# A change to a kernel

A Trainium2 kernel in raw Bass. Each change is traced through the code before it is run; then its result is given, and at the end why.

## The inputs

The reference program's inputs, by name, type and shape:

~~~text
x: float32 [4, 1024, 512]
ctx_768: float32 [4, 1024, 384]
L0_xattn_Wq: float32 [512, 1024]
L0_xattn_Wk: float32 [384, 1024]
L0_xattn_Wv: float32 [384, 1024]
L0_xattn_Wo: float32 [1024, 512]
L0_xattn_bo: float32 [512]
L0_xattn_gamma: float32 [512]
L0_xattn_beta: float32 [512]
L1_xattn_norm_w: float32 [512]
L1_xattn_wq: float32 [512, 512]
L1_xattn_wkv: float32 [384, 1024]
L1_xattn_wout: float32 [512, 512]
~~~

## The kernel

This version passes the check below. Parts that the changes do not touch are left out, as marked.

~~~python
from contextlib import ExitStack
import numpy as np
import concourse.bass as bass
from concourse import mybir
F32 = mybir.dt.float32
F32R = mybir.dt.float32r
F16 = mybir.dt.float16
ALU = mybir.AluOpType
ACT = mybir.ActivationFunctionType
AX = mybir.AxisListType
B, S, D, DC = 4, 1024, 512, 384
P = 128
TT = S // P
HALF = 512
HT = HALF // P
XC, CC = D // P, DC // P
HEADS = 16
D0, D1 = 64, D // HEADS
G0, G1 = P // D0, P // D1
TURNS0, TURNS1 = HEADS // G0, HEADS // G1
KT = S // P
LN_EPS = RMS_EPS = 1e-5
L2_EPS = 1e-12
QK_SCALE = 64.0
RING = 8
BANKS = 3
C_RING = 2
TURN = [(b, l, p) for b in range(B) for l in (0, 1) for p in range((TURNS0, TURNS1)[l])]
N_TURNS = len(TURN)
HEADS_OF = [(G0, G1)[l] for _, l, _ in TURN]
WIDTH_OF = [(D0, D1)[l] for _, l, _ in TURN]
UNITS_OF = [g // 2 for g in HEADS_OF]
ORDER = ((0, 0), (0, 1), (1, 0), (1, 1), (2, 0), (2, 1), (3, 0), (3, 1), (4, 0), (4, 1), (5, 0), (5, 1),
         (6, 0), (7, 0), (6, 1), (7, 1), (8, 0), (9, 0), (8, 1), (9, 1), (10, 0), (10, 1), (11, 0), (11, 1))
HALVES = [(b * (TURNS0 + TURNS1) + t, n) for b in range(B) for t, n in ORDER]
HALF_NO = {half: i + 1 for i, half in enumerate(HALVES)}
def first_turn(b, l):
    return TURN.index((b, l, 0))
class Entry:
    def __init__(self, kind, t, i=0):
        self.kind, self.t, self.i = kind, t, i
        self.full = self.act = self.dve = self.high = self.rope = None
        self.banks, self.before = (), ()
        self.cols = P
WORK = ("R", "T", "q", "k", "v", "kr", "qr", "kT", "qT", "den", "den_end", "out", "ct", "xt")
ACT_FREES = ("T", "v", "den", "ct", "xt")
HIGHS = ("q", "k", "kT", "qT")
def E(kind, t, *which):
    return [Entry(kind, t, i) for i in (which or (0,))]
def rowmaxes(t, half):
    return [Entry("R", t, (half, n, qt)) for n in range(2) for qt in range(HT)]
def transposed(l, b, half, *cs):
    return [Entry("xt", (b, l), (c, half)) for c in cs]
def context(b, *ts):
    s = []
    for t in ts:
        s += E("ct", b, t)
        if b > 0 and t + C_RING < TT:
            s += E("load_c", b, t + C_RING)
    return s
class Step:
    def __init__(self, t=None, n=None, kts=(), late=False):
        self.t, self.n, self.kts, self.late = t, n, kts, late
        self.first, self.early, self.fill, self.rest = [], [], [], []
def layer0_beside(b, p, n, t):
    nx, ah = t + 1, t + 2
    if p < 6:
        if n == 0:
            return [E("T", t, 1) + (E("k", nx, 1) if p == 0 and b > 0 else []), E("q", nx, 1), E("v", nx, 0), E("v", nx, 1)]
        return [E("T", nx, 0), E("q", ah, 0), E("k", ah, 0), E("k", ah, 1)]
    t6, t7, t8, t9 = (b * (TURNS0 + TURNS1) + i for i in (6, 7, 8, 9))
    return {(6, 0): [E("T", t6, 1), E("q", t7, 1), E("v", t7, 0), E("v", t7, 1) + E("T", t7, 0)],
            (7, 0): [[], E("kr", t8, 0), E("kr", t8, 1), []],
            (6, 1): [E("T", t7, 1), [], [], E("kT", t8, 0, 1) + E("norm_a", (b, 1), 0) + E("kr", t9, 0)],
            (7, 1): [E("norm_b", (b, 1), 0) + E("v", t8, 0) + transposed(1, b, 0, 0, 1, 2, 3) + E("qr", t8, 0),
                     E("v", t8, 1) + E("kr", t9, 1), E("qT", t8, 0), []]}[p, n]
def layer1_beside(b, p, n):
    t8, t9, t10, t11, t12, t13 = (b * (TURNS0 + TURNS1) + i for i in range(8, 14))
    s = {(0, 0): [E("qr", t9, 0), E("v", t9, 0), [], E("v", t9, 1), E("kT", t9, 0), E("kT", t9, 1),
                  E("qT", t9, 0) + E("norm_a", (b, 1), 1), E("norm_b", (b, 1), 1)],
         (1, 0): [transposed(1, b, 1, 0, 1), transposed(1, b, 1, 2, 3), E("qr", t8, 1), E("kr", t10, 0), [], E("qT", t8, 1),
                  E("qr", t9, 1), []],
         (0, 1): [E("kr", t10, 1), [], [], E("qT", t9, 1) + E("qr", t10, 0), [], [], E("qr", t10, 1), []],
         (1, 1): [E("v", t10, 0), [], E("v", t10, 1), E("kT", t10, 0, 1), E("kr", t11, 0), E("qT", t10, 0), [], []],
         (2, 0): [E("qT", t10, 1) + E("kr", t11, 1), E("v", t11, 0), [], E("v", t11, 1), E("qr", t11, 0), E("kT", t11, 0),
                  E("kT", t11, 1), []],
         (2, 1): [E("qr", t11, 1), [], [], E("qT", t11, 0), [], E("qT", t11, 1), [], []],
         (3, 0): [[] for _ in range(8)],
         (3, 1): [[] for _ in range(8)]}[p, n]
    more = ()
    if b < B - 1:
        more = {(1, 0): ((1, E("load_x", b + 1, 0, 1) + E("load_c", b + 1, *range(C_RING))),),
                (0, 1): ((4, E("norm_a", (b + 1, 0), 0)), (5, E("norm_b", (b + 1, 0), 0))),
                (1, 1): ((6, E("norm_a", (b + 1, 0), 1)), (7, E("norm_b", (b + 1, 0), 1))),
                (2, 0): ((4, context(b + 1, 0)), (5, context(b + 1, 1)), (6, context(b + 1, 2)), (7, context(b + 1, 3))),
                (2, 1): ((1, context(b + 1, 4)), (2, context(b + 1, 5)), (3, context(b + 1, 6)), (4, context(b + 1, 7)),
                         (6, transposed(0, b + 1, 0, 0, 1)), (7, transposed(0, b + 1, 0, 2, 3))),
                (3, 0): ((0, E("k", t12, 0)), (1, E("k", t12, 1)), (2, E("q", t12, 0)), (3, transposed(0, b + 1, 1, 0, 1)),
                         (4, transposed(0, b + 1, 1, 2, 3)), (6, E("q", t12, 1))),
                (3, 1): ((0, E("v", t12, 0)), (2, E("v", t12, 1)), (4, E("T", t12, 0)), (7, E("k", t13, 0) + E("q", t13, 0))),
                }.get((p, n), ())
    for at, entries in more:
        s[at] += entries
    return s
def maxima_beside(t, n):
    b, l, p = TURN[t]
    if l == 1:
        if p < TURNS1 - 1 or b == B - 1:
            return [[]] * 8
        r = rowmaxes(t + 1, 0) + rowmaxes(t + 1, 1)
        ends = (0, 0, 0, 0, 1, 2, 3, 4, 5, 6, 7, 8, 9, 10, 12, 14, 16)
        return [r[ends[8 * n + i]:ends[8 * n + i + 1]] for i in range(8)]
    for_turn, half = {(6, 0): (t + 1, 0), (7, 0): (t, 1)}.get((p, n), (t + 1, n))
    if p > 5 and n == 1:
        return [[]] * 4
    r = rowmaxes(for_turn, half)
    return [r[2 * i:2 * i + 2] for i in range(4)]
def add_results(half, t, n, beside):
    b, l, p = TURN[t]
    outs = [Entry("out", t, n * HT + i) for i in range(HT)]
    if len(half) == 8:
        beside[0] += E("den", t, n)
        half[2].early += E("recip", t, n)
        half[4].early += E("norm_o", t, n)
        each = 2 if (l, p) == (0, TURNS0 - 1) else 1
        for i in range(HT // each):
            beside[4 + i][:0] = outs[i * each:(i + 1) * each]
        if (l, p) == (1, TURNS1 - 1) and n == 0 and b < B - 1:
            beside[7] += E("swap", b + 1, 0)
        return
    beside[0][:0] = E("den", t, n)
    half[1].early += E("recip", t, n)
    half[2].early += E("norm_o", t, n)
    if l == 1:
        beside[2][:0] = outs[0:2]
        beside[3][:0] = outs[2:4] + E("swap", b + 1, 1)
    elif (p, n) == (7, 0):
        beside[2][:0] = outs[0:2]
        beside[3][:0] = outs[2:4]
    else:
        beside[2][:0] = outs[0:1]
        beside[3][:0] = outs[1:2]
def make_plan():
    first = Step()
    r = rowmaxes(0, 0) + rowmaxes(0, 1)
    for i, e in enumerate(r):
        e.banks = (BANKS + i % 2 * 2, BANKS + i % 2 * 2 + 1)
    first.fill = (context(0, 0, 1, 2, 3) + E("norm_a", (0, 0), 0) + E("norm_b", (0, 0), 0) + E("k", 0, 0)
                  + transposed(0, 0, 0, 0, 1, 2, 3) + E("q", 0, 0) + E("norm_a", (0, 0), 1) + context(0, 4, 5, 6, 7)
                  + E("k", 0, 1) + E("norm_b", (0, 0), 1))
# ... lines 151 to 154 left out
    first.late = True
    steps = [first]
    for j, (t, n) in enumerate(HALVES):
        b, l, p = TURN[t]
        n_steps = 8 if l else 4
        beside = layer1_beside(b, p, n) if l else layer0_beside(b, p, n, t)
        maxima = maxima_beside(t, n)
        per = KT // n_steps
        half = [Step(t, n, tuple(range(i * per, i * per + per))) for i in range(n_steps)]
        half[-1].late = (l, p, n) == (0, 6, 0)
        if j > 0:
            add_results(half, *HALVES[j - 1], beside)
        if j > 1 and TURN[HALVES[j - 1][0]][1] == 0:
            t0, n0 = HALVES[j - 2]
            if TURN[t0][1] == 0 and (TURN[t0][2], n0) != (7, 0):
                for i in range(2):
                    beside[i] = E("out", t0, n0 * HT + 2 + i) + beside[i]
        for i, st in enumerate(half):
            st.first, st.rest = maxima[i][:-1], maxima[i][-1:]
            st.fill = beside[i]
        if (l, p, n) == (0, 6, 0):
            st.fill = st.fill[:1] + st.rest + st.fill[1:]
            st.rest = []
        steps += half
    end = Step()
    t = N_TURNS - 1
    end.fill = E("den_end", t, 1) + E("norm_o", t, 1) + E("out", t, 4, 5, 6, 7)
# ... lines 182 to 188 left out
PLAN = make_plan()
def in_order(st):
    return st.first + st.early + st.fill + st.rest
def on_vector(st):
    at = max([n for n, e in enumerate(st.fill) if e.kind in WORK], default=0)
    if st.rest and st.fill and st.fill[at].kind in HIGHS:
        return st.first + st.early, st.fill[:at] + st.rest + st.fill[at:]
    return st.first + st.early, st.fill + st.rest
def number():
    items = {}
    last = [None] * (BANKS + 4)
    n = {"full": 0, "act": 0, "dve": 0, "high": 0, "rope": 0}
    for st in PLAN:
        lasts = [e for e in st.fill if e.kind in WORK][-1:]
        for e in in_order(st):
            items[e.kind, e.t, e.i] = e
            if st.t is not None:
                e.cols = WIDTH_OF[st.t]
            if e.kind not in WORK:
                continue
            if e.kind == "R":
                e.banks = e.banks or (0, 1)
            else:
                free = range(BANKS)
                if st.rest:
                    free = (2,) if e in lasts else (0, 1)
                e.banks = (min(free, key=lambda b: (last[b].full if last[b] else 0, b)),)
            e.before = list({last[b].full: last[b] for b in e.banks if last[b]}.values())
            n["full"] += 1
            e.full = n["full"]
            if e.kind in ACT_FREES:
                n["act"] += 1
                e.act = n["act"]
            if e.kind in HIGHS:
                n["high"] += 1
                e.high = n["high"]
            if e.kind in ("kr", "qr"):
                n["rope"] += 1
                e.rope = n["rope"]
            for b in e.banks:
                last[b] = e
        for part in on_vector(st):
            for e in part:
                if e.kind in WORK and e.kind not in ACT_FREES:
                    n["dve"] += 1
                    e.dve = n["dve"]
    return items
ITEM = number()
UNIT = [(t, n, kt, u) for t, n in HALVES for kt in range(KT) for u in range(UNITS_OF[t])]
UNIT_NO = {unit: i for i, unit in enumerate(UNIT)}
ADD_NO = {}
# ... lines 240 to 242 left out
def half_no(t, n):
    return HALF_NO[t, n]
def buffer_of(t, n):
    return HALF_NO[t, n] % 2
def block_no(t, n, kt):
    return (half_no(t, n) - 1) * KT + kt + 1
def adds_after(t, n, kt, u):
    return ADD_NO[t, n, max(kt, 1), u]
def turn0_no(t):
    b, _, p = TURN[t]
    return b * TURNS0 + p
def norm_no(which, half):
    b, l = which
    return 4 * b + 2 * l + half + 1
def build(nc, rows, x, ctx_in, wq0, wk0, wv0, wo0, bo, gamma, beta, norm_w, wq1, wkv1, wout1,
          cos_t, sin_t, ident_t, out):
    kv1 = wkv1.rearrange("(c p) n -> p c n", p=P)
    WEIGHTS = ({"q": wq0.rearrange("(c p) n -> p c n", p=P), "k": wk0.rearrange("(c p) n -> p c n", p=P),
# ... lines 261 to 265 left out
    out_rows = out.rearrange("b (t p) d -> b p t d", p=P)
    def tokens(half):
        return slice(half * HALF, (half + 1) * HALF)
    def tile(t):
        return slice(t * P, (t + 1) * P)
    def tiles_of(half):
        return slice(half * HT, (half + 1) * HT)
    with ExitStack() as ctx:
        def sb(name, shape, dt=F32, scope=ctx):
            return scope.enter_context(nc.sbuf_tensor(name, shape, dt))
        def sem(name):
            return ctx.enter_context(nc.semaphore(name))
# ... lines 278 to 294 left out
        hT = sb("hT", [P, XC, S])
        cT = sb("cT", [P, CC, S])
        wq = [sb(f"wq{i}", [P, XC, P]) for i in range(2)]
        wk = [sb(f"wk{i}", [P, CC, P]) for i in range(2)]
        wv = [sb(f"wv{i}", [P, CC, P]) for i in range(2)]
# ... lines 300 to 311 left out
        raw = [sb(f"raw_{n}", [P, TT, G1, D1]) for n in ("k", "q")]
        turned = [sb(f"turned{i}", [P, HT, G1, D1]) for i in range(2)]
        squares = [sb(f"squares{i}", [P, HT * G1, D1]) for i in range(2)]
        sumsq = [sb(f"sumsq{i}", [P, HT * G1]) for i in range(2)]
# ... lines 316 to 327 left out
        scores = ctx.enter_context(nc.psum_tensor("scores", [P, 4, HALF], F32))
        o_acc = ctx.enter_context(nc.psum_tensor("o_acc", [P, HALF], F32))
        work = ctx.enter_context(nc.psum_tensor("work", [P, BANKS, HALF], F32))
# ... lines 331 to 341 left out
        w_in = {(n, i): sem(f"w{n}_in{i}") for n in ("q", "k", "v", "o") for i in range(2)}
# ... lines 343 to 351 left out
        dve_freed = sem("dve_freed")
# ... lines 353 to 365 left out
        squares_ok = sem("squares_ok")
        sum_step = sem("sum_step")
        sumsq_ok = sem("sumsq_ok")
        turn_step = sem("turn_step")
        scaled_ok = sem("scaled_ok")
        block = ctx.enter_context(nc.Block())
        def unit_slot(t, n, kt, u):
            return UNIT_NO[t, n, kt, u] % RING
        def unit_banks(t, n, kt, u):
            first = 2 * (UNIT_NO[t, n, kt, u] % 2)
            return slice(first, first + 2)
        def wait_freed(eng, e):
            if e.act is not None:
                eng.wait_ge(act_freed, e.act)
            else:
                eng.wait_ge(dve_freed, e.dve)
        def context_tile(b, t):
            if b == 0:
                return first_c[:, t, :], c_in[t * C_RING // TT], 16
            return c_ring[:, t % C_RING, :], c_in[t % C_RING], 16 * ((b - 1) * TT // C_RING + t // C_RING + 2)
        def maxima_banks(e):
            return work[:, 0:2, :] if e.banks[0] < BANKS else scores[:, e.banks[0] - BANKS:e.banks[1] - BANKS + 1, :]
# ... lines 388 to 405 left out
            def load_weights(t, n):
                b, l, p = TURN[t]
                kinds = {"q": ("q", "qr"), "k": ("k", "kr"), "v": ("v",), "o": ("out",)}[n]
                if t >= 2:
                    sp.wait_ge(work_full, max(e.full for e in ITEM.values() if e.t == t - 2 and e.kind in kinds))
                if n == "o":
                    src, dst = WEIGHTS[l]["o"][p * P:(p + 1) * P, :], wo[t % 2][:, :]
                else:
                    src, dst = WEIGHTS[l][n][:, :, p * P:(p + 1) * P], {"q": wq, "k": wk, "v": wv}[n][t % 2][:, :, :]
                sp.dma_start(dst, src).then_inc(w_in[n, t % 2], 16)
            def load_x(b, half):
                if b > 0:
                    sp.wait_ge(work_full, ITEM["xt", (b - 1, 1), (XC - 1, half)].full)
                sp.dma_start(stage[:, tiles_of(half), :], x_rows[b, :, tiles_of(half), :]).then_inc(x_in[half], 16)
            def load_context(b, t):
                if t >= C_RING:
                    sp.wait_ge(work_full, ITEM["ct", b, t - C_RING].full)
                elif b > 1:
                    sp.wait_ge(work_full, ITEM["ct", b - 1, TT - C_RING + t].full)
                dst, done, _ = context_tile(b, t)
                sp.dma_start(dst, c_rows[b, :, t, :]).then_inc(done, 16)
            def load_resid(b, half):
                sp.dma_start(resid[:, tiles_of(half), :], x_rows[b, :, tiles_of(half), :]).then_inc(resid_in[half], 16)
            def store(b, half):
                sp.wait_ge(dve_freed, ITEM["out", first_turn(b, 1) + TURNS1 - 1, half * HT + HT - 1].dve)
                sp.dma_start(out_rows[b, :, tiles_of(half), :], resid[:, tiles_of(half), :]).then_inc(stored[half], 16)
            def send_sums(t, n):
                g, d, no = HEADS_OF[t], WIDTH_OF[t], half_no(t, n)
                sp.wait_ge(act_freed, ITEM["den", t, n].act)
                sp.dma_start(rows[0, 0:g, tokens(n)], sums[0:(g - 1) * d + 1:d, :]).then_inc(den_out, 16)
                sp.wait_ge(den_out, 16 * no)
                sp.wait_ge(recip_ok, no - 1)
                with nc.allow_non_contiguous_dma("runs of four sums"):
                    sp.dma_start(den_t[:, 0:g, :], rows[0, 0:g, tokens(n)].rearrange("h (p j) -> p h j", j=HT)).then_inc(den_in, 16)
            def send_recips(t, n):
                g, no = HEADS_OF[t], half_no(t, n)
                sp.wait_ge(recip_ok, no)
                with nc.allow_non_contiguous_dma("runs of four reciprocals"):
                    sp.dma_start(rows[1, 0:g, tokens(n)].rearrange("h (p j) -> p h j", j=HT), recip_t[:, 0:g, :]).then_inc(recip_out, 16)
                sp.wait_ge(recip_out, 16 * no)
                sp.wait_ge(o_norm_ok, no - 1)
                for h in range(G1):
                    row = h * g // G1
                    sp.dma_start(recip[h * D1:(h + 1) * D1, :], rows[1, row:row + 1, tokens(n)].to_broadcast([D1, HALF])).then_inc(recip_in, 16)
            def entry(e):
                if e.kind == "den":
                    send_sums(e.t, e.i)
                elif e.kind == "recip":
                    send_recips(e.t, e.i)
                elif e.kind in ("load_q", "load_k", "load_v", "load_o"):
                    load_weights(e.t, e.kind[-1])
                elif e.kind == "load_c":
                    load_context(e.t, e.i)
                elif e.kind == "load_x":
                    load_x(e.t, e.i)
                elif e.kind == "swap":
                    store(e.t - 1, e.i)
                    sp.wait_ge(stored[e.i], 16 * e.t)
                    load_resid(e.t, e.i)
# ... lines 465 to 490 left out
        def _(pe):
            def claim(e):
                for before in e.before:
                    wait_freed(pe, before)
            def columns(e):
                return [slice(c, c + e.cols) for c in range(0, P, e.cols)]
            def part(t, r):
                return slice(t * P + r.start, t * P + r.stop)
            def rowmax(e):
                half, n, qt = e.i
                claim(e)
                pe.wait_ge(high_ok, ITEM["k", e.t, n].high)
                pe.wait_ge(high_ok, ITEM["q", e.t, half].high)
                par = e.t % 2
                for h in range(G0):
                    r = slice(h * D0, (h + 1) * D0)
                    mm = pe.matmul(maxima_banks(e)[:, h, :], high[0, "q", par][r, tile(half * HT + qt)], high[0, "k", par][r, tokens(n)],
                                   start=True, stop=True)
                mm.then_inc(work_full, 1)
            def scored(t, n, kt):
                par, l = t % 2, TURN[t][1]
                if kt == 0:
                    if l == 0:
                        wait_freed(pe, ITEM["k", t, 0])
                        wait_freed(pe, ITEM["q", t, n])
                        wait_freed(pe, ITEM["T", t, n])
                    else:
                        wait_freed(pe, ITEM["kT", t, 0])
                        wait_freed(pe, ITEM["qT", t, n])
                if kt == KT // 2:
                    wait_freed(pe, ITEM["k" if l == 0 else "kT", t, 1])
                kh, kl, qh, ql = high[l, "k", par], low[l, "k", par], high[l, "q", par], low[l, "q", par]
                if (t, n, kt) == (0, 0, 0):
                    wait_freed(pe, ITEM["R", 0, (1, 1, HT - 1)])
                units = [UNIT_NO[t, n, kt, u] for u in range(UNITS_OF[t])]
                if units[-1] >= 2:
# ... lines 527 to 533 left out
                for i, (kk, qq) in enumerate(products):
                    for h in range(g):
# ... lines 536 to 538 left out
                        if i == len(products) - 1 and h % 2 == 1:
                            mm.then_inc(scores_ok, 1)
            def attend(t, n, kt):
                par, g, d = t % 2, HEADS_OF[t], WIDTH_OF[t]
                if kt == 0 and half_no(t, n) > 1:
                    pe.wait_ge(o_copied, half_no(t, n) - 1)
                if n == 0 and kt in (0, KT // 2):
                    wait_freed(pe, ITEM["v", t, 2 * kt // KT])
                pe.wait_ge(exp_ok, UNIT_NO[t, n, kt, UNITS_OF[t] - 1] + 1)
                for h in range(g):
                    mm = pe.matmul(o_acc[h * d:(h + 1) * d, :], v_tok[par][:, kt, h * d:(h + 1) * d],
                                   probs[:, unit_slot(t, n, kt, h // 2), h % 2, :], start=(kt == 0), stop=(kt == KT - 1))
                mm.then_inc(av_ok, 1)
            def entry(e):
                if e.kind not in WORK:
                    return
                claim(e)
                par = e.t % 2 if e.kind not in ("ct", "xt") else None
                w = work[:, e.banks[0], :]
                if e.kind in ("q", "k", "v", "qr", "kr"):
                    pe.wait_ge(w_in[e.kind[0], par], 16 * (e.t // 2 + 1))
                    b, l, p = TURN[e.t]
                    if p == 0:
                        if e.kind in ("k", "v"):
                            wait_freed(pe, ITEM["ct", b, HT * e.i + HT - 1])
                        elif e.kind in ("q", "qr"):
                            wait_freed(pe, ITEM["xt", (b, l), (XC - 1, e.i)])
                    wt = {"k": wk, "q": wq, "v": wv}[e.kind[0]][par]
                    src, n_c = (hT, XC) if e.kind[0] == "q" else (cT, CC)
                    if e.kind in ("q", "k"):
                        for c in range(n_c):
                            for r in columns(e):
                                mm = pe.matmul(w[r, :], wt[:, c, r], src[:, c, tokens(e.i)], start=(c == 0), stop=(c == n_c - 1))
                    else:
                        for j in range(HT):
                            for c in range(n_c):
                                for r in columns(e):
                                    mm = pe.matmul(w[r, tile(j)], src[:, c, part(HT * e.i + j, r)], wt[:, c, :], start=(c == 0), stop=(c == n_c - 1))
                elif e.kind == "T":
                    pe.wait_ge(neg_max_ok, 2 * turn0_no(e.t) + e.i + 1)
                    for j in range(HT):
                        for r in columns(e):
                            mm = pe.matmul(w[r, tile(j)], neg_max[:, j, r], ident[:, :], start=True, stop=True)
                elif e.kind in ("kT", "qT"):
                    which = "kq".index(e.kind[0])
                    pe.wait_ge(scaled_ok, ITEM[e.kind[0] + "r", e.t, e.i].rope)
                    for j in range(HT):
                        mm = pe.transpose(w[:, tile(j)], raw[which][:, HT * e.i + j, :, :].rearrange("p h d -> p (h d)"), ident[:, :])
                elif e.kind in ("den", "den_end"):
                    g, d = HEADS_OF[e.t], WIDTH_OF[e.t]
                    pe.wait_ge(add_ok, ADD_NO[e.t, e.i, KT - 1, UNITS_OF[e.t] - 1])
                    for h in range(g):
                        mm = pe.matmul(w[h * d:(h + 1) * d, :], ones[TURN[e.t][1]][:, 0:d], acc[buffer_of(e.t, e.i)][:, h, :], start=True, stop=True)
                elif e.kind == "out":
                    n = e.i // HT
                    if e.i % HT == 0:
                        pe.wait_ge(o_norm_ok, half_no(e.t, n))
                        pe.wait_ge(w_in["o", par], 16 * (e.t // 2 + 1))
                    for r in columns(e):
                        mm = pe.matmul(w[r, :], o_sum[buffer_of(e.t, n)][:, part(e.i % HT, r)], wo[par][:, :], start=True, stop=True)
                elif e.kind == "ct":
                    src, done, value = context_tile(e.t, e.i)
                    pe.wait_ge(done, value)
                    for c in range(CC):
                        mm = pe.transpose(w[:, tile(c)], src[:, tile(c)], ident[:, :])
                elif e.kind == "xt":
                    c, half = e.i
                    pe.wait_ge(xn_ok, norm_no(e.t, half))
                    for j in range(HT):
                        mm = pe.transpose(w[:, tile(j)], stage[:, HT * half + j, tile(c)], ident[:, :])
                mm.then_inc(work_full, 1)
            pe.wait_ge(ident_in, 16)
            pe.wait_ge(consts_ok, 1)
            run(rowmax, scored, attend, entry)
        @block.scalar
        def _(act):
            def scored(t, n, kt):
                for u in range(UNITS_OF[t]):
                    no = UNIT_NO[t, n, kt, u]
                    if no >= RING:
                        before = UNIT[no - RING]
                        act.wait_ge(av_ok, block_no(*before[:3]))
                        act.wait_ge(add_ok, adds_after(*before))
                    act.wait_ge(scores_ok, no + 1)
                    act.activation(probs[:, no % RING, :, :], scores[:, unit_banks(t, n, kt, u), :], ACT.Exp,
                                   scale=(1.0, float(D1) ** 0.5 / QK_SCALE ** 2)[TURN[t][1]]).then_inc(exp_ok, 1)
            def attended(t, n, kt):
                if kt == KT - 1:
                    act.wait_ge(av_ok, block_no(t, n, kt))
                    act.activation(o_sum[buffer_of(t, n)][:, :], o_acc[:, :], ACT.Copy).then_inc(o_copied, 1)
            def entry(e):
                if e.kind not in WORK or e.kind in ("out", "den_end"):
                    return
                w = work[:, e.banks[0], :]
                par = e.t % 2 if e.kind not in ("ct", "xt") else None
                if e.kind in HIGHS:
                    act.wait_ge(work_full, e.full)
                    act.activation(high[TURN[e.t][1], e.kind[0], par][:, tokens(e.i)], w, ACT.Copy).then_inc(high_ok, 1)
                elif e.kind == "T":
                    act.wait_ge(work_full, e.full)
                    act.activation(shift[par][:, tokens(e.i)], w, ACT.Copy).then_inc(act_freed, 1)
                elif e.kind == "v":
                    act.wait_ge(work_full, e.full)
                    act.activation(v_tok[par][:, tiles_of(e.i), :].rearrange("p t d -> p (t d)"), w, ACT.Copy).then_inc(act_freed, 1)
                elif e.kind in ("kr", "qr"):
                    if e.rope > 2:
                        act.wait_ge(sumsq_ok, e.rope - 2)
                    act.wait_ge(work_full, e.full)
                    act.activation(squares[e.rope % 2][:, :, :].rearrange("p a d -> p (a d)"), w, ACT.Square).then_inc(squares_ok, 1)
                elif e.kind == "den":
                    if half_no(e.t, e.i) > 1:
                        act.wait_ge(den_out, 16 * (half_no(e.t, e.i) - 1))
                    act.wait_ge(work_full, e.full)
                    act.activation(sums[:, :], w, ACT.Copy).then_inc(act_freed, 1)
                elif e.kind == "ct":
                    act.wait_ge(work_full, e.full)
                    act.activation(cT[:, :, tile(e.i)], w[:, 0:DC].rearrange("p (c j) -> p c j", j=P), ACT.Copy).then_inc(act_freed, 1)
                elif e.kind == "xt":
                    c, half = e.i
                    scale, bias = ((affine[:, 0, c:c + 1], affine[:, 1, c:c + 1]), (affine[:, 2, c:c + 1], 0.0))[e.t[1]]
                    act.wait_ge(work_full, e.full)
                    act.activation(hT[:, c, tokens(half)], w, ACT.Identity, scale=scale, bias=bias).then_inc(act_freed, 1)
# ... lines 661 to 663 left out
        def _(dve):
            def rowmax(e):
                half, n, qt = e.i
                if (n, qt) == (0, 0) and (e.t, half) != (0, 0):
                    dve.wait_ge(neg_max_ok, 2 * turn0_no(e.t) + half)
                dve.wait_ge(work_full, e.full)
                dve.tensor_reduce(tile_max[:, qt, :, n:n + 1], maxima_banks(e), AX.X, ALU.max, negate=True).then_inc(dve_freed, 1)
                if (n, qt) == (1, HT - 1):
                    dve.wait_ge(dve_freed, e.dve)
                    dve.tensor_reduce(neg_max[:, :, 0:D0 + 1:D0], tile_max[:, :, :, :], AX.X, ALU.min).then_inc(neg_max_ok, 1)
# ... lines 674 to 688 left out
            def normalize_sums(t, n):
                if (t, n) == HALVES[-1]:
                    dve.wait_ge(dve_freed, ITEM["den_end", t, n].dve)
                else:
                    dve.wait_ge(recip_in, 16 * G1 * half_no(t, n))
                dve.wait_ge(o_copied, half_no(t, n))
                o = o_sum[buffer_of(t, n)]
                dve.tensor_tensor(o[:, :], o[:, :], recip[:, :], ALU.mult).then_inc(o_norm_ok, 1)
            def row_stats(which, half):
                b, l = which
                no = norm_no(which, half)
# ... lines 700 to 702 left out
                else:
                    dve.wait_ge(dve_freed, ITEM["out", first_turn(b, 1) - 1, half * HT + HT - 1].dve)
                for t in range(half * HT, half * HT + HT):
                    v = dve.bn_stats(stats[:, t, :], src[:, t, :])
# ... lines 707 to 714 left out
                if l == 0:
                    dve.tensor_scalar(var_eps[:, ts], mv[:, ts, 1], LN_EPS, None, ALU.add).then_inc(var_ok, 1)
                else:
                    step = 2 * (2 * b + half)
                    dve.tensor_tensor(mean_sq[:, ts], mv[:, ts, 0], mv[:, ts, 0], ALU.mult).then_inc(mean_sq_step, 1)
                    dve.wait_ge(mean_sq_step, step + 1)
                    dve.tensor_tensor(mean_sq[:, ts], mean_sq[:, ts], mv[:, ts, 1], ALU.add).then_inc(mean_sq_step, 1)
                    dve.wait_ge(mean_sq_step, step + 2)
                    dve.tensor_scalar(var_eps[:, ts], mean_sq[:, ts], RMS_EPS, None, ALU.add).then_inc(var_ok, 1)
            def row_norm(which, half):
                b, l = which
                if l == 1:
                    dve.wait_ge(work_full, ITEM["xt", (b, 0), (XC - 1, half)].full)
                dve.wait_ge(rstd_ok, norm_no(which, half))
                for t in range(half * HT, half * HT + HT):
                    if l == 0:
                        v = dve.tensor_scalar(stage[:, t, :], stage[:, t, :], mv[:, t, 0:1], rstd[:, t:t + 1], ALU.subtract, ALU.mult)
                    else:
                        v = dve.tensor_scalar(stage[:, t, :], resid[:, t, :], rstd[:, t:t + 1], None, ALU.mult)
                v.then_inc(xn_ok, 1)
            def rotate(e, w):
# ... lines 736 to 738 left out
                c4 = cos[:, ts, :].unsqueeze(2).broadcast_to([P, HT, G1, D1])
                s4 = sin[:, ts, :].unsqueeze(2).broadcast_to([P, HT, G1, D1])
                dve.wait_ge(squares_ok, no)
                dve.tensor_tensor(raw[which][:, ts, :, :], w, c4, ALU.mult)
                if no > 2:
                    dve.wait_ge(scaled_ok, no - 2)
                dve.tensor_tensor(turned[no % 2][:, :, :, 0:mid], w[:, :, :, mid:D1], s4[:, :, :, 0:mid], ALU.mult)
                dve.tensor_tensor(turned[no % 2][:, :, :, mid:D1], w[:, :, :, 0:mid], s4[:, :, :, mid:D1], ALU.mult).then_inc(dve_freed, 1)
                dve.tensor_reduce(sumsq[no % 2][:, :], squares[no % 2][:, :, :], AX.X, ALU.add).then_inc(sum_step, 1)
                dve.wait_ge(sum_step, no)
                dve.tensor_scalar(sumsq[no % 2][:, :], sumsq[no % 2][:, :], L2_EPS ** 2, QK_SCALE ** -2, ALU.max, ALU.mult).then_inc(sumsq_ok, 1)
            def entry(e):
                w = work[:, e.banks[0], :] if e.banks and e.banks[0] < BANKS else None
                if e.kind in HIGHS:
                    l, n, par = TURN[e.t][1], e.kind[0], e.t % 2
                    hi = high[l, n, par][:, tokens(e.i)]
                    dve.wait_ge(work_full, e.full)
                    dve.wait_ge(high_ok, e.high)
                    dve.tensor_tensor(low[l, n, par][:, tokens(e.i)], w, hi.bitcast(F32) if l == 0 else hi, ALU.subtract).then_inc(dve_freed, 1)
                elif e.kind in ("kr", "qr"):
                    rotate(e, w)
                elif e.kind == "out":
                    n = e.i // HT
                    if e.i % HT == 0:
                        b, l, p = TURN[e.t]
                        if (l, p) == (0, 0):
                            dve.wait_ge(bias_ok, 2 * b + n + 1)
                    dve.wait_ge(work_full, e.full)
                    dve.tensor_tensor(resid[:, e.i, :], w, resid[:, e.i, :], ALU.add).then_inc(dve_freed, 1)
                elif e.kind == "den_end":
                    dve.wait_ge(work_full, e.full)
                    dve.reciprocal(recip[:, :], w).then_inc(dve_freed, 1)
                elif e.kind == "norm_o":
                    normalize_sums(e.t, e.i)
                elif e.kind == "recip":
                    g, no = HEADS_OF[e.t], half_no(e.t, e.i)
                    dve.wait_ge(den_in, 16 * no)
                    if no > 1:
                        dve.wait_ge(recip_out, 16 * (no - 1))
                    dve.reciprocal(recip_t[:, 0:g, :], den_t[:, 0:g, :]).then_inc(recip_ok, 1)
                elif e.kind == "norm_a":
                    row_stats(e.t, e.i)
                elif e.kind == "norm_b":
                    row_norm(e.t, e.i)
# ... lines 783 to 789 left out
        def _(pool):
            def finish_rotation(e):
                which, no, ts = "kq".index(e.kind[0]), e.rope, tiles_of(e.i)
                vec = raw[which][:, ts, :, :]
                pool.wait_ge(sumsq_ok, no)
                pool.tensor_tensor(inv[no % 2][:, :], sumsq[no % 2][:, :], power[:, :], ALU.pow).then_inc(turn_step, 1)
                pool.wait_ge(dve_freed, e.dve)
                pool.tensor_tensor(vec, vec, turned[no % 2][:, :, :, :], ALU.add).then_inc(turn_step, 1)
                pool.wait_ge(turn_step, 2 * no)
                vec = vec.rearrange("p t h d -> p (t h) d")
                pool.tensor_tensor(vec, vec, inv[no % 2][:, :].unsqueeze(2).broadcast_to([P, HT * G1, D1]), ALU.mult).then_inc(scaled_ok, 1)
            def add_bias(b, half):
                ts = tiles_of(half)
                if b == 0:
                    pool.wait_ge(xn_ok, norm_no((0, 0), 1))
                pool.wait_ge(resid_in[half], 16 * (b + 1))
                pool.tensor_tensor(resid[:, ts, :], resid[:, ts, :], bo_all[:, :].unsqueeze(1).broadcast_to([P, HT, D]), ALU.add).then_inc(bias_ok, 1)
            def entry(e):
                if e.kind in ("kr", "qr"):
                    finish_rotation(e)
                elif e.kind == "norm_a":
                    ts = tiles_of(e.i)
                    pool.wait_ge(var_ok, norm_no(e.t, e.i))
                    pool.tensor_tensor(rstd[:, ts], var_eps[:, ts], power[:, 0:HT], ALU.pow).then_inc(rstd_ok, 1)
                elif e.kind == "add_bias":
                    add_bias(e.t, e.i)
                elif e.kind == "swap":
                    add_bias(e.t, e.i)
# ... lines 818 to 821 left out
_INS = ['x', 'ctx_768', 'L0_xattn_Wq', 'L0_xattn_Wk', 'L0_xattn_Wv', 'L0_xattn_Wo', 'L0_xattn_bo', 'L0_xattn_gamma',
        'L0_xattn_beta', 'L1_xattn_norm_w', 'L1_xattn_wq', 'L1_xattn_wkv', 'L1_xattn_wout']
_OUTS = [((B, S, D), 'float32')]
def rope_tables():
    inv_freq = 1.0 / 10000.0 ** (np.arange(0, D1, 2, dtype=np.float32) / D1)
    freqs = np.einsum('i,j->ij', np.arange(S, dtype=np.float32), inv_freq)
    emb = np.concatenate([freqs, freqs], axis=-1)
    sign = np.where(np.arange(D1) < D1 // 2, -1.0, 1.0)
    return np.cos(emb).astype(np.float32), (np.sin(emb) * sign).astype(np.float32)
def kernel(**inputs):
# ... lines 832 to 840 left out
    for name, a in given.items():
        arrays[f"in_{name}_dram"] = a
        args.append(nc.dram_tensor(f"in_{name}_dram", a.shape, _mybir.dt.from_np(a.dtype), kind="ExternalInput").ap())
    for i, (shape, dtype) in enumerate(_OUTS):
        dt = _mybir.dt.from_np(_np.dtype(dtype))
        args.append(nc.dram_tensor(f"out_{i}_dram", shape, dt, kind="ExternalOutput").ap())
    rows = nc.dram_tensor("rows_dram", (2, G1, S), _mybir.dt.float32, kind="Internal").ap()
# ... lines 848 to 852 left out
~~~

## The check

Each version is built for the chip and then run in the instruction-level simulator with its race detector on. The run must end, and the outputs must be finite and agree with the reference within bounds. A version can fail by a data race, a semaphore race, a deadlock, NaN or inf, wrong values, a read of memory that it has not written, or a refusal by the build. The simulator fills memory that was never written with NaN and refuses most reads of bytes that still belong to an earlier tile.

## Change 1, to the kernel above

~~~diff
--- before.py
+++ after.py
@@ -41,12 +41,14 @@
         self.kind, self.t, self.i = kind, t, i
         self.full = self.act = self.dve = self.high = self.rope = None
         self.banks, self.before = (), ()
-        self.cols = P
+        self.cols, self.led = P, False
 WORK = ("R", "T", "q", "k", "v", "kr", "qr", "kT", "qT", "den", "den_end", "out", "ct", "xt")
 ACT_FREES = ("T", "v", "den", "ct", "xt")
 HIGHS = ("q", "k", "kT", "qT")
 def E(kind, t, *which):
     return [Entry(kind, t, i) for i in (which or (0,))]
+def lead(kind, t, i):
+    return [Entry("lead", t, (kind, i))]
 def rowmaxes(t, half):
     return [Entry("R", t, (half, n, qt)) for n in range(2) for qt in range(HT)]
 def transposed(l, b, half, *cs):
@@ -69,35 +71,38 @@
             return [E("T", t, 1) + (E("k", nx, 1) if p == 0 and b > 0 else []), E("q", nx, 1), E("v", nx, 0), E("v", nx, 1)]
         return [E("T", nx, 0), E("q", ah, 0), E("k", ah, 0), E("k", ah, 1)]
     t6, t7, t8, t9 = (b * (TURNS0 + TURNS1) + i for i in (6, 7, 8, 9))
-    return {(6, 0): [E("T", t6, 1), E("q", t7, 1), E("v", t7, 0), E("v", t7, 1) + E("T", t7, 0)],
+    return {(6, 0): [E("T", t6, 1), E("q", t7, 1), E("v", t7, 0) + E("T", t7, 0), E("v", t7, 1)],
             (7, 0): [[], E("kr", t8, 0), E("kr", t8, 1), []],
             (6, 1): [E("T", t7, 1), [], [], E("kT", t8, 0, 1) + E("norm_a", (b, 1), 0) + E("kr", t9, 0)],
-            (7, 1): [E("norm_b", (b, 1), 0) + E("v", t8, 0) + transposed(1, b, 0, 0, 1, 2, 3) + E("qr", t8, 0),
+            (7, 1): [E("norm_b", (b, 1), 0) + lead("v", t8, 0) + transposed(1, b, 0, 0, 1, 2, 3) + E("v", t8, 0) + E("qr", t8, 0),
                      E("v", t8, 1) + E("kr", t9, 1), E("qT", t8, 0), []]}[p, n]
 def layer1_beside(b, p, n):
     t8, t9, t10, t11, t12, t13 = (b * (TURNS0 + TURNS1) + i for i in range(8, 14))
-    s = {(0, 0): [E("qr", t9, 0), E("v", t9, 0), [], E("v", t9, 1), E("kT", t9, 0), E("kT", t9, 1),
-                  E("qT", t9, 0) + E("norm_a", (b, 1), 1), E("norm_b", (b, 1), 1)],
-         (1, 0): [transposed(1, b, 1, 0, 1), transposed(1, b, 1, 2, 3), E("qr", t8, 1), E("kr", t10, 0), [], E("qT", t8, 1),
-                  E("qr", t9, 1), []],
-         (0, 1): [E("kr", t10, 1), [], [], E("qT", t9, 1) + E("qr", t10, 0), [], [], E("qr", t10, 1), []],
-         (1, 1): [E("v", t10, 0), [], E("v", t10, 1), E("kT", t10, 0, 1), E("kr", t11, 0), E("qT", t10, 0), [], []],
-         (2, 0): [E("qT", t10, 1) + E("kr", t11, 1), E("v", t11, 0), [], E("v", t11, 1), E("qr", t11, 0), E("kT", t11, 0),
-                  E("kT", t11, 1), []],
-         (2, 1): [E("qr", t11, 1), [], [], E("qT", t11, 0), [], E("qT", t11, 1), [], []],
+    s = {(0, 0): [lead("qr", t9, 0), E("qr", t9, 0), lead("v", t9, 0), E("v", t9, 0) + E("kT", t9, 0), E("qT", t9, 0),
+                  E("kT", t9, 1) + E("norm_a", (b, 1), 1), lead("v", t9, 1) + E("norm_b", (b, 1), 1), E("v", t9, 1)],
+         (1, 0): [transposed(1, b, 1, 0, 1, 2, 3), lead("qr", t8, 1), E("qr", t8, 1), lead("kr", t10, 0), E("kr", t10, 0),
+                  E("qT", t8, 1), lead("qr", t9, 1), E("qr", t9, 1)],
+         (0, 1): [lead("kr", t10, 1), E("kr", t10, 1), lead("qr", t10, 0), E("qr", t10, 0), E("qT", t9, 1), lead("qr", t10, 1),
+                  E("qr", t10, 1), E("kT", t10, 0, 1)],
+         (1, 1): [lead("v", t10, 0), E("v", t10, 0) + E("qT", t10, 0), lead("kr", t11, 0) + E("qT", t10, 1), E("kr", t11, 0),
+                  lead("v", t10, 1), E("v", t10, 1), lead("kr", t11, 1), E("kr", t11, 1)],
+         (2, 0): [lead("qr", t11, 0), E("qr", t11, 0), lead("v", t11, 0) + E("kT", t11, 0), E("v", t11, 0) + E("kT", t11, 1),
+                  lead("qr", t11, 1), E("qT", t11, 0), E("qr", t11, 1), lead("v", t11, 1)],
+         (2, 1): [E("v", t11, 1), E("qT", t11, 1), [], [], [], [], [], []],
          (3, 0): [[] for _ in range(8)],
          (3, 1): [[] for _ in range(8)]}[p, n]
     more = ()
     if b < B - 1:
-        more = {(1, 0): ((1, E("load_x", b + 1, 0, 1) + E("load_c", b + 1, *range(C_RING))),),
-                (0, 1): ((4, E("norm_a", (b + 1, 0), 0)), (5, E("norm_b", (b + 1, 0), 0))),
-                (1, 1): ((6, E("norm_a", (b + 1, 0), 1)), (7, E("norm_b", (b + 1, 0), 1))),
-                (2, 0): ((4, context(b + 1, 0)), (5, context(b + 1, 1)), (6, context(b + 1, 2)), (7, context(b + 1, 3))),
-                (2, 1): ((1, context(b + 1, 4)), (2, context(b + 1, 5)), (3, context(b + 1, 6)), (4, context(b + 1, 7)),
-                         (6, transposed(0, b + 1, 0, 0, 1)), (7, transposed(0, b + 1, 0, 2, 3))),
-                (3, 0): ((0, E("k", t12, 0)), (1, E("k", t12, 1)), (2, E("q", t12, 0)), (3, transposed(0, b + 1, 1, 0, 1)),
-                         (4, transposed(0, b + 1, 1, 2, 3)), (6, E("q", t12, 1))),
-                (3, 1): ((0, E("v", t12, 0)), (2, E("v", t12, 1)), (4, E("T", t12, 0)), (7, E("k", t13, 0) + E("q", t13, 0))),
+        nb = b + 1
+        more = {(1, 0): ((1, E("load_x", nb, 0, 1) + E("load_c", nb, *range(C_RING))),),
+                (1, 1): ((5, E("norm_a", (nb, 0), 0)), (6, E("norm_b", (nb, 0), 0))),
+                (2, 1): ((0, E("norm_a", (nb, 0), 1)), (1, context(nb, 0, 1)), (2, context(nb, 2, 3) + transposed(0, nb, 0, 0, 1)),
+                         (2, E("norm_b", (nb, 0), 1)), (3, context(nb, 4, 5) + transposed(0, nb, 0, 2, 3)), (4, context(nb, 6, 7)),
+                         (5, transposed(0, nb, 1, 0, 1)), (6, transposed(0, nb, 1, 2, 3)), (7, lead("k", t12, 0))),
+                (3, 0): ((0, E("k", t12, 0)), (1, E("k", t12, 1)), (2, lead("q", t12, 0)), (3, E("q", t12, 0)), (4, lead("q", t12, 1)),
+                         (5, E("q", t12, 1))),
+                (3, 1): ((0, lead("v", t12, 0)), (1, E("v", t12, 0)), (2, lead("v", t12, 1)), (3, E("v", t12, 1)), (4, E("T", t12, 0)),
+                         (7, E("k", t13, 0) + E("q", t13, 0))),
                 }.get((p, n), ())
     for at, entries in more:
         s[at] += entries
@@ -108,18 +113,26 @@
         if p < TURNS1 - 1 or b == B - 1:
             return [[]] * 8
         r = rowmaxes(t + 1, 0) + rowmaxes(t + 1, 1)
-        ends = (0, 0, 0, 0, 1, 2, 3, 4, 5, 6, 7, 8, 9, 10, 12, 14, 16)
+        ends = (0, 0, 0, 0, 0, 0, 0, 2, 4, 6, 8, 10, 12, 14, 16, 16, 16)
         return [r[ends[8 * n + i]:ends[8 * n + i + 1]] for i in range(8)]
-    for_turn, half = {(6, 0): (t + 1, 0), (7, 0): (t, 1)}.get((p, n), (t + 1, n))
     if p > 5 and n == 1:
         return [[]] * 4
-    r = rowmaxes(for_turn, half)
-    return [r[2 * i:2 * i + 2] for i in range(4)]
-def add_results(half, t, n, beside):
+    if (p, n) == (5, 1):
+        r = rowmaxes(t + 1, 1) + rowmaxes(t + 2, 0)[:1]
+        ends = (0, 2, 5, 7, 9)
+    elif (p, n) == (6, 0):
+        r = rowmaxes(t + 1, 0)[1:]
+        ends = (0, 2, 5, 7, 7)
+    else:
+        r = rowmaxes(t, 1) if p == 7 else rowmaxes(t + 1, n)
+        ends = (0, 2, 4, 6, 8)
+    return [r[ends[i]:ends[i + 1]] for i in range(4)]
+def add_results(half, t, n, beside, maxima):
     b, l, p = TURN[t]
     outs = [Entry("out", t, n * HT + i) for i in range(HT)]
     if len(half) == 8:
-        beside[0] += E("den", t, n)
+        at = 0 if maxima[0] else len(beside[0])
+        beside[0][at:at] = E("den", t, n)
         half[2].early += E("recip", t, n)
         half[4].early += E("norm_o", t, n)
         each = 2 if (l, p) == (0, TURNS0 - 1) else 1
@@ -161,20 +174,24 @@
         maxima = maxima_beside(t, n)
         per = KT // n_steps
         half = [Step(t, n, tuple(range(i * per, i * per + per))) for i in range(n_steps)]
-        half[-1].late = (l, p, n) == (0, 6, 0)
         if j > 0:
-            add_results(half, *HALVES[j - 1], beside)
+            add_results(half, *HALVES[j - 1], beside, maxima)
         if j > 1 and TURN[HALVES[j - 1][0]][1] == 0:
             t0, n0 = HALVES[j - 2]
             if TURN[t0][1] == 0 and (TURN[t0][2], n0) != (7, 0):
                 for i in range(2):
                     beside[i] = E("out", t0, n0 * HT + 2 + i) + beside[i]
+        if (l, p, n) in ((0, 5, 1), (0, 6, 0)):
+            beside[2] += beside[1][:1]
+            beside[1] = maxima[1][1:2] + beside[1][1:]
+            maxima[1] = maxima[1][::2]
+        if (l, p, n) == (0, 6, 0):
+            beside[2] = maxima[2][1:] + beside[2][1:] + beside[2][:1]
+            maxima[2] = maxima[2][:1]
         for i, st in enumerate(half):
-            st.first, st.rest = maxima[i][:-1], maxima[i][-1:]
+            at = 1 if len(maxima[i]) == 1 and not (l == 1 or (p, n) == (7, 1)) else len(maxima[i]) - 1
+            st.first, st.rest = maxima[i][:at], maxima[i][at:]
             st.fill = beside[i]
-        if (l, p, n) == (0, 6, 0):
-            st.fill = st.fill[:1] + st.rest + st.fill[1:]
-            st.rest = []
         steps += half
     end = Step()
     t = N_TURNS - 1
@@ -195,25 +212,37 @@
         return st.first + st.early, st.fill[:at] + st.rest + st.fill[at:]
     return st.first + st.early, st.fill + st.rest
 def number():
-    items = {}
+    items = {(e.kind, e.t, e.i): e for st in PLAN for e in in_order(st)}
     last = [None] * (BANKS + 4)
     n = {"full": 0, "act": 0, "dve": 0, "high": 0, "rope": 0}
     for st in PLAN:
-        lasts = [e for e in st.fill if e.kind in WORK][-1:]
+        lasts = [e for e in st.fill if e.kind in WORK + ("lead",) and e.kind != "R"][-1:]
         for e in in_order(st):
-            items[e.kind, e.t, e.i] = e
+            at_end = e in lasts
             if st.t is not None:
                 e.cols = WIDTH_OF[st.t]
+            led = e.kind == "lead"
+            if led:
+                e = items[e.i[0], e.t, e.i[1]]
+                e.led = True
             if e.kind not in WORK:
                 continue
-            if e.kind == "R":
+            if e.led and not led:
+                pass
+            elif e.kind == "R":
                 e.banks = e.banks or (0, 1)
             else:
                 free = range(BANKS)
                 if st.rest:
-                    free = (2,) if e in lasts else (0, 1)
+                    free = (2,) if at_end else (0, 1)
+                free = [b for b in free if last[b] is None or last[b].full is not None]
                 e.banks = (min(free, key=lambda b: (last[b].full if last[b] else 0, b)),)
-            e.before = list({last[b].full: last[b] for b in e.banks if last[b]}.values())
+            if led or not e.led:
+                e.before = list({last[b].full: last[b] for b in e.banks if last[b]}.values())
+                for b in e.banks:
+                    last[b] = e
+            if led:
+                continue
             n["full"] += 1
             e.full = n["full"]
             if e.kind in ACT_FREES:
@@ -225,8 +254,6 @@
             if e.kind in ("kr", "qr"):
                 n["rope"] += 1
                 e.rope = n["rope"]
-            for b in e.banks:
-                last[b] = e
         for part in on_vector(st):
             for e in part:
                 if e.kind in WORK and e.kind not in ACT_FREES:
@@ -549,31 +576,44 @@
                     mm = pe.matmul(o_acc[h * d:(h + 1) * d, :], v_tok[par][:, kt, h * d:(h + 1) * d],
                                    probs[:, unit_slot(t, n, kt, h // 2), h % 2, :], start=(kt == 0), stop=(kt == KT - 1))
                 mm.then_inc(av_ok, 1)
+            def project(e, parts):
+                w = work[:, e.banks[0], :]
+                par = e.t % 2
+                pe.wait_ge(w_in[e.kind[0], par], 16 * (e.t // 2 + 1))
+                b, l, p = TURN[e.t]
+                if p == 0:
+                    if e.kind in ("k", "v"):
+                        wait_freed(pe, ITEM["ct", b, HT * e.i + HT - 1])
+                    elif e.kind in ("q", "qr"):
+                        wait_freed(pe, ITEM["xt", (b, l), (XC - 1, e.i)])
+                wt = {"k": wk, "q": wq, "v": wv}[e.kind[0]][par]
+                src, n_c = (hT, XC) if e.kind[0] == "q" else (cT, CC)
+                if e.kind in ("q", "k"):
+                    lo, hi = ((0, n_c), (0, n_c // 2), (n_c // 2, n_c))[parts]
+                    for c in range(lo, hi):
+                        for r in columns(e):
+                            mm = pe.matmul(w[r, :], wt[:, c, r], src[:, c, tokens(e.i)], start=(c == 0), stop=(c == n_c - 1))
+                else:
+                    lo, hi = ((0, HT), (0, HT // 2), (HT // 2, HT))[parts]
+                    for j in range(lo, hi):
+                        for c in range(n_c):
+                            for r in columns(e):
+                                mm = pe.matmul(w[r, tile(j)], src[:, c, part(HT * e.i + j, r)], wt[:, c, :], start=(c == 0), stop=(c == n_c - 1))
+                return mm
             def entry(e):
+                if e.kind == "lead":
+                    e = ITEM[e.i[0], e.t, e.i[1]]
+                    claim(e)
+                    project(e, 1)
+                    return
                 if e.kind not in WORK:
                     return
-                claim(e)
+                if not e.led:
+                    claim(e)
                 par = e.t % 2 if e.kind not in ("ct", "xt") else None
                 w = work[:, e.banks[0], :]
                 if e.kind in ("q", "k", "v", "qr", "kr"):
-                    pe.wait_ge(w_in[e.kind[0], par], 16 * (e.t // 2 + 1))
-                    b, l, p = TURN[e.t]
-                    if p == 0:
-                        if e.kind in ("k", "v"):
-                            wait_freed(pe, ITEM["ct", b, HT * e.i + HT - 1])
-                        elif e.kind in ("q", "qr"):
-                            wait_freed(pe, ITEM["xt", (b, l), (XC - 1, e.i)])
-                    wt = {"k": wk, "q": wq, "v": wv}[e.kind[0]][par]
-                    src, n_c = (hT, XC) if e.kind[0] == "q" else (cT, CC)
-                    if e.kind in ("q", "k"):
-                        for c in range(n_c):
-                            for r in columns(e):
-                                mm = pe.matmul(w[r, :], wt[:, c, r], src[:, c, tokens(e.i)], start=(c == 0), stop=(c == n_c - 1))
-                    else:
-                        for j in range(HT):
-                            for c in range(n_c):
-                                for r in columns(e):
-                                    mm = pe.matmul(w[r, tile(j)], src[:, c, part(HT * e.i + j, r)], wt[:, c, :], start=(c == 0), stop=(c == n_c - 1))
+                    mm = project(e, 2 if e.led else 0)
                 elif e.kind == "T":
                     pe.wait_ge(neg_max_ok, 2 * turn0_no(e.t) + e.i + 1)
                     for j in range(HT):
@@ -739,14 +779,14 @@
                 c4 = cos[:, ts, :].unsqueeze(2).broadcast_to([P, HT, G1, D1])
                 s4 = sin[:, ts, :].unsqueeze(2).broadcast_to([P, HT, G1, D1])
                 dve.wait_ge(squares_ok, no)
-                dve.tensor_tensor(raw[which][:, ts, :, :], w, c4, ALU.mult)
                 if no > 2:
                     dve.wait_ge(scaled_ok, no - 2)
-                dve.tensor_tensor(turned[no % 2][:, :, :, 0:mid], w[:, :, :, mid:D1], s4[:, :, :, 0:mid], ALU.mult)
-                dve.tensor_tensor(turned[no % 2][:, :, :, mid:D1], w[:, :, :, 0:mid], s4[:, :, :, mid:D1], ALU.mult).then_inc(dve_freed, 1)
                 dve.tensor_reduce(sumsq[no % 2][:, :], squares[no % 2][:, :, :], AX.X, ALU.add).then_inc(sum_step, 1)
                 dve.wait_ge(sum_step, no)
                 dve.tensor_scalar(sumsq[no % 2][:, :], sumsq[no % 2][:, :], L2_EPS ** 2, QK_SCALE ** -2, ALU.max, ALU.mult).then_inc(sumsq_ok, 1)
+                dve.tensor_tensor(raw[which][:, ts, :, :], w, c4, ALU.mult)
+                dve.tensor_tensor(turned[no % 2][:, :, :, 0:mid], w[:, :, :, mid:D1], s4[:, :, :, 0:mid], ALU.mult)
+                dve.tensor_tensor(turned[no % 2][:, :, :, mid:D1], w[:, :, :, 0:mid], s4[:, :, :, mid:D1], ALU.mult).then_inc(dve_freed, 1)
             def entry(e):
                 w = work[:, e.banks[0], :] if e.banks and e.banks[0] < BANKS else None
                 if e.kind in HIGHS:
~~~

### Trace

1. Hunks in order.
 - `Entry` gains `led`, and `lead()` makes a non-WORK entry.
 - `layer0_beside` and `layer1_beside` move projections, transposes, norms and contexts. This touches `work` banks, `raw`, `high`, `v_tok`, `cT`, `hT`, `stage`.
 - `maxima_beside` redistributes R entries.
 - `add_results` moves `den`.
 - `make_plan` drops one `late`, and moves outs and R in halves (5,1) and (6,0).
 - `number` reserves a bank at the lead.
 - On the PE, `project` splits a product into two parts.
 - `rotate` puts the sum of squares first.

2. Does a lead keep its bank? At a lead, `e = items[...]`, `e.banks` and `e.before` are set and `last[b] = e` while `full` is None. Others are kept out by `last[b].full is not None`. R ignores that filter with `e.banks or (0, 1)`, and would then wait for a later PE result. Leads exist in (7,1) and in layer 1. R exists in layer 0 outside (6,1),(7,1), and in (3,0),(3,1).
 - New `ends`: (3,0) step 6 takes R0-1 and step 7 takes R2-3. (3,1) steps 0 to 5 take R4-15, two each.
 - In (3,0) the last lead, q12 1, is opened at step 4 and closed at step 5, before R0.
 - In (3,1) step 0, `maxima[0]` is non-empty, so `at = 0` and the fill is [den, lead v]. The lead is in `lasts` and gets bank 2. Step 1 closes it and R stays on 0,1. Steps 2 and 3 repeat this with `free = [2]`, v12 0 having its number already.
 No R meets a held bank.

3. Can `free` be empty? Open intervals in layer 1 are (0,0): 0-1, 2-3, 6-7; (1,0): 1-2, 3-4, 6-7; (0,1): 0-1, 2-3, 5-6; (1,1): 0-1, 2-3, 4-5, 6-7; (2,0): 0-1, 2-3, 4-6, 7 into (2,1) 0; (2,1) 7 into (3,0) 0. One bank is held at a time, leaving two. In (7,1) step 0 the four xt and the held v share three banks. Closed.

4. Accumulation across the split. For k, `n_c` is 3: parts 1 and 2 are c=0 and c=1,2. For q they are c=0,1 and c=2,3. `start=(c == 0)` occurs once per column group. The Trainium skill's PSUM page says a first matmul clears written bits over its own 2 KiB bank and quadrants only, so score or `o_acc` work in other banks leaves the partial sum's bits alone. For v, kr, qr the split is by j, each j complete in its part. `e.cols` is fixed on the real entry during numbering, before emission, so both parts use the same columns. The lead's `mm` has no increment, and the final part has `then_inc(work_full, 1)`.

5. Half (5,1), turns relative to b. Before the edits: beside = [out4/6, den5/0, T6/0], [out4/7, q7/0], [out5/0, k7/0], [out5/1, k7/1]. Maxima counts are 2,3,2,2. After: step 1 first R2, fill [R3, q7/0], rest R4; step 2 fill [out5/0, k7/0, out4/7]; step 3 first R7 of t6, rest R0 of t7.
 - R0 of t7 needs `high` k7/0 and q7/0, from steps 2 and 1. On vector it precedes k7/1, which it does not need.
 - Its `tile_max` write waits `neg_max_ok` ≥ 14, which R7 of t6 half 1 supplies.
 - out4/7 now follows out5/0. It reads `o_sum` buffer 0 (half 10). The next writer is the copy of half 12, behind `av_ok` of that half's last block, later on PE. Matmuls complete in program order per the skill, so the read is over.

6. Half (6,0): r = R1..R7 of t7, counts 2,3,2,0. Step 0 R1 | R2. Step 1 R3, fill [R4, q7/1], rest R5. Step 2 first R6, fill [R7, v7/0, T7/0, out5/3, out5/4], no rest. In step 3 the list is empty and `at` = -1; both slices are empty. Does T7/0 get `neg_max_ok` = 15? R7 precedes it on PE and on vector. Banks: v takes 2, T takes 0 after R7 is freed, out5/3 takes 1, out5/4 takes 2 after v. No cycle.

7. The dropped `late`: `run` is left out. The only printed need is `wait_freed(pe, ITEM["T", t, n])` for (7,0). T7/0 is now in step 2 of (6,0), ahead of all of step 3, so scoring the next half before step 3's fill finds it issued. k7 and q7/0 were issued in (5,1).

8. `raw` reuse. A rotation writes `raw` after `squares_ok`, which follows `work_full` of kr/qr. The earlier transpose must precede it on PE.
 - k half 0: kT8 (6,1)3 before kr9 there; kT9 (0,0)3, kr10 (1,0)4; kT10 (0,1)7, kr11 (1,1)3.
 - k half 1: kT9 (0,0)5, kr10 (0,1)1; kT10 (0,1)7, kr11 (1,1)7.
 - q half 0: qT8 (7,1)2, qr9 (0,0)1; qT9 (0,0)4, qr10 (0,1)3; qT10 (1,1)1, qr11 (2,0)1.
 - q half 1: qT8 (1,0)5, qr9 (1,0)7; qT9 (0,1)4, qr10 (0,1)6; qT10 (1,1)2, qr11 (2,0)6.
 All ordered.

9. `high` reuse and deadlines. kT10 at (0,1)7 overwrites `high[1,"k",0]` during half (8,1). That half's last scoring must be issued before step 7's fill. The place of `scored` in `run` is left out, but kT10 is in the fill of its last step and the remaining `late` marks only the first step. Each layer 1 half's inputs come before its predecessor's last step: kT8, qT8/0 by (7,1)2; kT9/0, qT9/0 by (0,0)4 and kT9/1 by (0,0)5; qT8/1 by (1,0)5; qT9/1 by (0,1)4; kT10, qT10/0 by (1,1)1; qT10/1 by (1,1)2; kT11, qT11/0 by (2,0)5; qT11/1 by (2,1)1; and so does the next batch's T12/0, by (3,1)4.

10. Next batch. cT: v11/1 at (2,1)0 precedes ct at step 1. hT: qr11/1 at (2,0)6 precedes xt at (2,1)2. The k12 lead at (2,1)7 waits on ct 3, issued at step 2. Norm order stays half 0 then half 1, and norm_b half 1 (step 2) precedes its xt (step 5). At (0,0)5, norm_a waits for out7/7. `beside[5][:0] = outs[2:4]` puts it in front. R15 at (3,1)5 rewrites `neg_max` after T12/0 at step 4.

11. `rotate`. `scaled_ok` ≥ no-2 now guards `sumsq`, `raw` and `turned`, all after it. Pool waits `sumsq_ok` for the pow and `dve_freed` ≥ `e.dve` for `raw` and `turned`. The increment is on the last bank read, and ACT's read is behind `squares_ok`. `sum_step` still separates the reduce and the scaling. Closed.

12. Weight loads. Placement (left-out `make_plan` lines) is unseen. `load_weights` waits the max `full` of t-2, which also covers leads since PE is in order. Its last uses still precede the new leads: qr9/1 (1,0)7 before the qr11 lead (2,0)0; v9/1 (0,0)7 before the v11 lead (2,0)2. One exposure: the qr11 lead stands before `den` in (2,0)0, so a `load_q` queued after that `den` on SP would close a cycle. Nothing printed shows that placement.

13. Weighing. No printed line yields a race, an unwritten read or a cycle. The riskiest new access is a partial sum left open across steps, closed by `free = [b for b in free if last[b] is None or last[b].full is not None]` together with bank 2 in the R steps. What remains is the unseen load placement and `run`. The forecast is a pass, with deadlock as the main alternative.

Verdict before the run: it passes the check (chance of passing: 82 in 100).

### Result

The version passed the check. It also gave the right result on a Trainium2 chip.

## Why change 1 passed

A near version failed with a data race:

~~~text
RaceCondition: Single-core race (core 0)
WRITE(sumsq1) without proper synchronization with prior op READ(sumsq1) which is Pool instruction #18, but this WRITE is only synchronized with Pool instructions through #17.
Prior Instruction I-40610 :  PL TensorTensor wait:S[sumsq_ok]>=3 out=[dt.float32@inv1_set:[[16, 128], [1, 16]]] in=[dt.float32@sumsq1_set:[[16, 128], [1, 16]], dt.float32@power_set:[[16, 128], [1, 16]]] op=AluOpType.pow  update:S[turn_step]++1
Current Instruction I-34964 : DVE TensorReduce wait:S[squares_ok]>=5 out=[dt.float32@sumsq1_set:[[16, 128], [1, 16]]] in=[dt.float32@squares1_set:[[512, 128], [32, 16], [1, 32]]] op=AluOpType.add axis=AxisListType.X  update:S[sum_step]++1
~~~

From that version to this one:

~~~diff
--- before.py
+++ after.py
@@ -780,10 +780,10 @@
                 s4 = sin[:, ts, :].unsqueeze(2).broadcast_to([P, HT, G1, D1])
                 dve.wait_ge(squares_ok, no)
+                if no > 2:
+                    dve.wait_ge(scaled_ok, no - 2)
                 dve.tensor_reduce(sumsq[no % 2][:, :], squares[no % 2][:, :, :], AX.X, ALU.add).then_inc(sum_step, 1)
                 dve.wait_ge(sum_step, no)
                 dve.tensor_scalar(sumsq[no % 2][:, :], sumsq[no % 2][:, :], L2_EPS ** 2, QK_SCALE ** -2, ALU.max, ALU.mult).then_inc(sumsq_ok, 1)
                 dve.tensor_tensor(raw[which][:, ts, :, :], w, c4, ALU.mult)
-                if no > 2:
-                    dve.wait_ge(scaled_ok, no - 2)
                 dve.tensor_tensor(turned[no % 2][:, :, :, 0:mid], w[:, :, :, mid:D1], s4[:, :, :, 0:mid], ALU.mult)
                 dve.tensor_tensor(turned[no % 2][:, :, :, mid:D1], w[:, :, :, 0:mid], s4[:, :, :, mid:D1], ALU.mult).then_inc(dve_freed, 1)
~~~

The easiest place to break is the reuse of `sumsq[no % 2]` in `rotate`. The change moves the reduce that writes it from the end of the function to the front. Its reader two rotations back is Pool's `pow`, which reads `sumsq[no % 2]` after `sumsq_ok`.

The near version moved the reduce above `dve.wait_ge(scaled_ok, no - 2)`. Its message names both sides: the `pow` waiting `sumsq_ok>=3` (rotation 3) and the reduce waiting `squares_ok>=5` (rotation 5), both on `sumsq1`. The remaining wait does not help. Before squaring for rotation 5, ACT waits `sumsq_ok` at 3, which is VectorE's own increment and the same one that releases the `pow`. It shows that the value was written, not that Pool has read it.

In this version `scaled_ok` at 3 comes first. Pool increments it on the rotation's last multiply, which sits behind `pool.wait_ge(turn_step, 2 * no)`, and that count needs the `pow` of that rotation finished. The kernel before the change had the same protection, since its wait stood before `turned`, ahead of the reduce.

The rule, from code and message: with no barrier between, a buffer that another engine reads is rewritten only behind a wait for an increment that follows the end of that read.

The trace in hindsight. The forecast was right. Step 11 decided it: "`scaled_ok` ≥ no-2 now guards `sumsq`, `raw` and `turned`". It left out the link through `turn_step` that makes `scaled_ok` cover the `pow`, and step 13 ranked the split bank as riskier.

Step 7 is false in "The only printed need is `wait_freed(pe, ITEM["T", t, n])`": at `kt == 0` layer 0 has three waits, for k, q and T. Its next sentences place all three, so the finding stands. Step 3's list of open intervals in layer 1 is incomplete: it omits (3,0) 2-3 and 4-5 and (3,1) 0-1 and 2-3. Each of these also holds one bank, and in (3,1) the steps with R leave the lead only bank 2, as step 2 found, so `free` is still never empty.

Steps 7 and 9 rested on the left-out `run`, step 12 on left-out load placement. The simulator pass settles those doubts for the check: no cycle through a weight load and no race on `high` was reported. The correct chip run is separate evidence.

To carry over. When a write to a double-buffered tile is moved earlier within a function, check that the wait covering its previous reader on another engine moves ahead of it too; a wait on the writer's own increment does not cover that reader.
